# Delta-rule layer: ordering of the XF refill, and the copy-out of the product blocks to n_dram shared between the SP and ACT queues

A Trainium2 kernel in raw Bass, reviewed for correctness before it was run.

## The reference

~~~python
import numpy as np
import jax
import jax.numpy as jnp
def _softmax(x, axis=-1):
    return jax.nn.softmax(x, axis=axis)
def _gelu(x):
    return jax.nn.gelu(x, approximate=True)
def _silu(x):
    return jax.nn.silu(x)
def _sigmoid(x):
    return jax.nn.sigmoid(x)
def _layernorm(x, axis=-1, eps=1e-05):
    m = jnp.mean(x, axis=axis, keepdims=True)
    v = jnp.var(x, axis=axis, keepdims=True)
    return (x - m) / jnp.sqrt(v + eps)
def _scatter_add(tgt, idx, src, axis=0):
    return tgt.at[idx].add(src)
def _segment_sum(src, seg, n):
    return jax.ops.segment_sum(src, seg, n)
kernel_name = 'mk_prb_d1_jaxref_r8_8d8976'
def setup_inputs(seed: int=0):
    np.random.seed(seed)
    _w = jnp.asarray
    def _L0_attn_setup():
        import jax, jax.numpy as jnp
        import numpy as np
        B, T, DM, H, DH = (4, 256, 128, 16, 64)
        DI = H * DH
        CLIP = 1.0
        LN_EPS = 1e-05
        key = jax.random.key(seed)
        ks = jax.random.split(key, 9)
        def xav(k, shape):
            lim = float(np.sqrt(6.0 / (shape[0] + shape[1])))
            return jax.random.uniform(k, shape, jnp.float32, -lim, lim)
        def kai(k, shape):
            lim = float(1.0 / np.sqrt(shape[1]))
            return jax.random.uniform(k, shape, jnp.float32, -lim, lim)
        return {'x': jax.random.normal(ks[0], (B, T, DM), jnp.float32), 'Wq': xav(ks[1], (DI, DM)), 'Wk': xav(ks[2], (DI, DM)), 'Wv': xav(ks[3], (DI, DM)), 'Wa': kai(ks[4], (DI, DM)), 'ba': jnp.full((DI,), 3.0, jnp.float32), 'Wb': kai(ks[5], (H, DM)), 'bb': jnp.zeros((H,), jnp.float32), 'Wg': kai(ks[6], (H, DM)), 'bg': jnp.zeros((H,), jnp.float32), 'WaR': kai(ks[7], (DI, DM)), 'baR': jnp.full((DI,), 3.0, jnp.float32), 'Wo': xav(ks[8], (DM, DI)), 'ln_w': jnp.ones((DM,), jnp.float32), 'ln_b': jnp.zeros((DM,), jnp.float32)}
    _L0_attn_in = _L0_attn_setup()
    def _L0_ffn_setup():
        import jax, jax.numpy as jnp
        import numpy as np
        D_IN, D_HID = (128, 512)
        def _ternary(key, shape):
            return jax.random.randint(key, shape, -1, 2).astype(jnp.float32)
        def _tlin(x, w, s):
            return jnp.einsum('bsi,oi->bso', x, w) * s
        key = jax.random.key(seed)
        ks = jax.random.split(key, 12)
        inv = lambda fan: 1.0 / np.sqrt(fan).astype(np.float32)
        return {'x': jax.random.normal(ks[0], (4, 256, D_IN), dtype=jnp.float32), 'w1_w': _ternary(ks[1], (D_HID, D_IN)), 'w1_s': jax.random.uniform(ks[2], (D_HID,), dtype=jnp.float32) * inv(D_IN), 'w2_w': _ternary(ks[3], (D_HID, D_IN)), 'w2_s': jax.random.uniform(ks[4], (D_HID,), dtype=jnp.float32) * inv(D_IN), 'h1_w': _ternary(ks[5], (D_HID, D_HID)), 'h1_s': jax.random.uniform(ks[6], (D_HID,), dtype=jnp.float32) * inv(D_HID), 'h2_w': _ternary(ks[7], (D_HID, D_HID)), 'h2_s': jax.random.uniform(ks[8], (D_HID,), dtype=jnp.float32) * inv(D_HID), 'w3_w': _ternary(ks[9], (D_IN, D_HID)), 'w3_s': jax.random.uniform(ks[10], (D_IN,), dtype=jnp.float32) * inv(D_HID)}
    _L0_ffn_in = _L0_ffn_setup()
    _d = {'L0_attn_x': _L0_attn_in['x'], 'L0_attn_Wq': _L0_attn_in['Wq'], 'L0_attn_Wk': _L0_attn_in['Wk'], 'L0_attn_Wv': _L0_attn_in['Wv'], 'L0_attn_Wa': _L0_attn_in['Wa'], 'L0_attn_ba': _L0_attn_in['ba'], 'L0_attn_Wb': _L0_attn_in['Wb'], 'L0_attn_bb': _L0_attn_in['bb'], 'L0_attn_Wg': _L0_attn_in['Wg'], 'L0_attn_bg': _L0_attn_in['bg'], 'L0_attn_WaR': _L0_attn_in['WaR'], 'L0_attn_baR': _L0_attn_in['baR'], 'L0_attn_Wo': _L0_attn_in['Wo'], 'L0_attn_ln_w': _L0_attn_in['ln_w'], 'L0_attn_ln_b': _L0_attn_in['ln_b'], 'L0_ffn_w1_w': _L0_ffn_in['w1_w'], 'L0_ffn_w1_s': _L0_ffn_in['w1_s'], 'L0_ffn_w2_w': _L0_ffn_in['w2_w'], 'L0_ffn_w2_s': _L0_ffn_in['w2_s'], 'L0_ffn_h1_w': _L0_ffn_in['h1_w'], 'L0_ffn_h1_s': _L0_ffn_in['h1_s'], 'L0_ffn_h2_w': _L0_ffn_in['h2_w'], 'L0_ffn_h2_s': _L0_ffn_in['h2_s'], 'L0_ffn_w3_w': _L0_ffn_in['w3_w'], 'L0_ffn_w3_s': _L0_ffn_in['w3_s']}
    _x0 = _d['L0_attn_x']
    _d['L0_attn_x'] = jax.random.normal(jax.random.fold_in(jax.random.key(seed), 1), (16, 256, 128), dtype=_x0.dtype)
    del _x0
    return _d
def reference(L0_attn_x, L0_attn_Wq, L0_attn_Wk, L0_attn_Wv, L0_attn_Wa, L0_attn_ba, L0_attn_Wb, L0_attn_bb, L0_attn_Wg, L0_attn_bg, L0_attn_WaR, L0_attn_baR, L0_attn_Wo, L0_attn_ln_w, L0_attn_ln_b, L0_ffn_w1_w, L0_ffn_w1_s, L0_ffn_w2_w, L0_ffn_w2_s, L0_ffn_h1_w, L0_ffn_h1_s, L0_ffn_h2_w, L0_ffn_h2_s, L0_ffn_w3_w, L0_ffn_w3_s):
    def _L0_attn_ref(x, Wq, Wk, Wv, Wa, ba, Wb, bb, Wg, bg, WaR, baR, Wo, ln_w, ln_b):
        import jax, jax.numpy as jnp
        import numpy as np
        B, T, DM, H, DH = (4, 256, 128, 16, 64)
        DI = H * DH
        CLIP = 1.0
        LN_EPS = 1e-05
        Bs, Ts, _ = x.shape
        residual = x
        mu = jnp.mean(x, -1, keepdims=True)
        var = jnp.mean((x - mu) ** 2, -1, keepdims=True)
        xn = (x - mu) / jnp.sqrt(var + LN_EPS) * ln_w + ln_b
        q = (xn @ Wq.T).reshape(Bs, Ts, H, DH)
        k = (xn @ Wk.T).reshape(Bs, Ts, H, DH)
        v = (xn @ Wv.T).reshape(Bs, Ts, H, DH)
        alpha = jax.nn.sigmoid(xn @ Wa.T + ba).reshape(Bs, Ts, H, DH)
        aR = jax.nn.sigmoid(xn @ WaR.T + baR).reshape(Bs, Ts, H, DH)
        beta = jax.nn.sigmoid(xn @ Wb.T + bb)
        gamma = jax.nn.sigmoid(xn @ Wg.T + bg)
        tm = lambda a: jnp.moveaxis(a, 1, 0)
        xs = (tm(q), tm(k), tm(v), tm(alpha), tm(aR), tm(beta), tm(gamma))
        S0 = jnp.zeros((Bs, H, DH, DH), x.dtype)
        def step(carry, inp):
            S, R = carry
            q_t, k_t, v_t, a_t, aR_t, b_t, g_t = inp
            kn = k_t / jnp.maximum(jnp.linalg.norm(k_t, axis=-1, keepdims=True), 1e-12)
            pred = jnp.einsum('bhji,bhj->bhi', S, kn)
            r = jnp.clip(v_t - pred, -CLIP, CLIP)
            S = a_t[..., None] * S
            kp = jnp.einsum('bhd,bhde->bhe', kn, S)
            S = S + b_t[..., None, None] * kn[..., None] * (v_t - kp)[..., None, :]
            o = jnp.einsum('bhji,bhj->bhi', S, q_t)
            R = aR_t[..., None] * R
            kpR = jnp.einsum('bhd,bhde->bhe', kn, R)
            R = R + g_t[..., None, None] * kn[..., None] * (r - kpR)[..., None, :]
            o = o + jnp.einsum('bhji,bhj->bhi', R, q_t)
            return ((S, R), o)
        _, os = jax.lax.scan(step, (S0, S0), xs)
        out = jnp.moveaxis(os, 0, 1).reshape(Bs, Ts, DI) @ Wo.T
        return out + residual
    def _L0_ffn_ref(x, w1_w, w1_s, w2_w, w2_s, h1_w, h1_s, h2_w, h2_s, w3_w, w3_s):
        import jax, jax.numpy as jnp
        import numpy as np
        D_IN, D_HID = (128, 512)
        def _ternary(key, shape):
            return jax.random.randint(key, shape, -1, 2).astype(jnp.float32)
        def _tlin(x, w, s):
            return jnp.einsum('bsi,oi->bso', x, w) * s
        h = jax.nn.silu(_tlin(x, w1_w, w1_s)) * _tlin(x, w2_w, w2_s)
        h = jax.nn.gelu(_tlin(h, h1_w, h1_s), approximate=False)
        h = jax.nn.gelu(_tlin(h, h2_w, h2_s), approximate=False)
        return _tlin(h, w3_w, w3_s)
    x = L0_attn_x
    xn = _layernorm(x, axis=-1)
    x = x + _L0_attn_ref(xn, L0_attn_Wq, L0_attn_Wk, L0_attn_Wv, L0_attn_Wa, L0_attn_ba, L0_attn_Wb, L0_attn_bb, L0_attn_Wg, L0_attn_bg, L0_attn_WaR, L0_attn_baR, L0_attn_Wo, L0_attn_ln_w, L0_attn_ln_b) + _L0_ffn_ref(xn, L0_ffn_w1_w, L0_ffn_w1_s, L0_ffn_w2_w, L0_ffn_w2_s, L0_ffn_h1_w, L0_ffn_h1_s, L0_ffn_h2_w, L0_ffn_h2_s, L0_ffn_w3_w, L0_ffn_w3_s)
    return x
_drawn_inputs = setup_inputs
def setup_inputs(seed=0):
    import zlib
    import numpy as np
    out = dict(_drawn_inputs(seed))
    spreads = {'L0_attn_ba': (3.0, 0.2),
     'L0_attn_bb': (0.0, 0.1),
     'L0_attn_bg': (0.0, 0.1),
     'L0_attn_baR': (3.0, 0.2),
     'L0_attn_ln_w': (1.0, 0.2),
     'L0_attn_ln_b': (0.0, 0.1)}
    factors = {}
    for name, (base, spread) in spreads.items():
        noise = np.random.default_rng([zlib.crc32(name.encode()), seed]).standard_normal(out[name].shape)
        drawn = base * np.exp(spread * noise) if base else spread * noise
        out[name] = jnp.asarray(drawn.astype(out[name].dtype))
    for name, factor in factors.items():
        out[name] = (out[name] * factor).astype(out[name].dtype)
    return out
~~~

## The kernel before

This version failed with a data race:

~~~text
RaceCondition: Single-core race (core 0)
WRITE(XF) without proper synchronization with prior op READ(XF) which is DVE instruction #3012, but this WRITE is only synchronized with DVE instructions through #3011. The current op is SDMA packets on HWDGE queue of SP (qSPDynamicHW) engines 0,1,2,3,4,5,6,7,8,9,10,11,12,13,14,15 (#1325 on engine 0).
Prior Instruction I-45806 : DVE StreamTranspose wait:S[ry_ps]>=244 out=[dt.float32@Zf0_set:[[1024, 128], [1, 1024]]] in=[dt.float32@XF_set:[[1024, 128], [1, 1024]]]  update:S[zt]++1
Current Instruction I-2183 :  SP DMACopy wait:S[nx0]>=63 out=[dt.float32@XF_set:[[1024, 32], [64, 16], [1, 32]]] in=[dt.float32@x_dram_set+65536:[[32, 32], [1024, 16], [1, 32]]] queue=qSPDynamicHW mode=Copy oob_is_err=True cce_op=AluOpType.bypass single_packet=False ant_dge_precooked=True  update:S[x_in]+=16
~~~

Parts that the change does not touch are left out, as marked.

~~~python
import math
from contextlib import ExitStack
import numpy as np
import concourse.bass as bass
from concourse import mybir
F32 = mybir.dt.float32
I32 = mybir.dt.int32
ALU = mybir.AluOpType
ACT = mybir.ActivationFunctionType
AX = mybir.AxisListType
P = 128
B, T, DM = 16, 256, 128
H, DH = 16, 64
DI = H * DH
HID = 512
NBLK = B * T // P
QD = H // 4
NQ = B * QD
LAST = NQ - 1
C = 64
NCH = T // C
SUB = 32
MID = SUB // 2 - 1
BASE = 16
NM = 2 * NCH * 2
RING = 4
EPS = 1e-5
NORM_MIN2 = 1e-24
NORM_SHIFT = 20
EXP_MAX = 180.0
FFN_TOK = 512
GROUPS = B * T // FFN_TOK
LANE_STEPS = 2 * (BASE - 1) + 1
OPS = 6
WCOLS = 5 * 256
KF_S, QF_S, KP_S, KF_R, QF_R = range(5)
M_ID, M_BD, M_TRI, M_Z0, M_Z1 = 0, 128, 256, 448, 480
NCONST = 512
SEMAPHORES = {
# ... lines 40 to 51 left out
    "x_zeroed": "x_dram holds zeros",
    "w_loaded": "projection weights", "wo_loaded": "rows of Wo", "beta_in": "beta and gamma of the quad on all partitions (2 DMAs)",
    "k_ps": "k in PSUM", "q_ps": "q in PSUM", "a_ps": "S's decay gate in PSUM", "n2_ps": "squared norms", "r_ps": "R's decay gate in PSUM",
    "v_ps": "v in PSUM, tokens on partitions", "k_sq": "squares of k", "q_sb": "q in SBUF", "ea_sb": "exp(-z) of S", "er_sb": "exp(-z) of R",
# ... lines 56 to 62 left out
    "kend": "k decayed to the chunk's end", "kT_ps": "turned in PSUM (2)", "kT_sb": "turned in SBUF (2)",
    "pr_ps": "products in PSUM (6 a quad)", "pr_sb": "masked in SBUF (6 a quad)",
    "n_out": "N's diagonal blocks in DRAM (8 DMAs a quad)", "n_in": "one block a lane (2 DMAs)",
    "lane_step": "GpSimd's steps of the substitution (LANE_STEPS a quad)",
    "x_out": "inverses of 16 in DRAM (2 DMAs)", "x_in": "on their blocks (4 DMAs)", "zt": "turned",
    "nx0": "N X in PSUM, level 0", "p0_sb": "negated in SBUF", "zd0": "times Z in PSUM", "z0": "Z's 32-blocks complete",
    "xc": "turned", "nx1": "N X in PSUM, level 1", "p1_sb": "negated in SBUF", "zd1": "times Z in PSUM", "z1": "Z complete",
# ... lines 70 to 88 left out
def delta_rule_layer(nc, x, win, woT, wbg_in, bbg_in, nb_in, lnw, lnb,
                     w1T, w2T, h1T, h2T, w3T, s1, s2, sh1, sh2, s3, consts, out):
    ctx = ExitStack()
    with ctx:
        def sb(name, cols, dt=F32, rows=P):
            return ctx.enter_context(nc.sbuf_tensor(name, [rows, cols], dt))
        bank = [ctx.enter_context(nc.psum_tensor(f"bank{i}", [P, 512], F32)) for i in range(8)]
        s = {name: ctx.enter_context(nc.semaphore(name)) for name in SEMAPHORES}
# ... lines 97 to 109 left out
        with ExitStack() as pa:
            def sa(name, cols):
                return pa.enter_context(nc.sbuf_tensor(name, [P, cols], F32))
# ... lines 113 to 130 left out
        with ExitStack() as pb:
            def sbb(name, cols, rows=P):
                return pb.enter_context(nc.sbuf_tensor(name, [rows, cols], F32))
            def ring(name, n, cols):
                return [sbb(f"{name}{i}", cols) for i in range(n)]
            wt = sbb("wt", WCOLS)
            wo = ring("wo", 2, 2 * DM)
# ... lines 138 to 155 left out
            KQF = ring("KQF", RING, 5 * 2 * (T - C))
# ... lines 157 to 159 left out
            AS = ring("AS", 3, NCH * 2 * 3 * C)
            AR = ring("AR", 3, NCH * 2 * 2 * C)
# ... lines 162 to 165 left out
            XF = sbb("XF", NM * C)
# ... lines 167 to 178 left out
            oS = sbb("oS", 2 * T)
        n_dram = nc.dram_tensor("n_dram", (2, 4, NM, SUB, SUB), F32).ap()
        x_dram = nc.dram_tensor("x_dram", (2, 4, NM, SUB, SUB), F32).ap()
        beta_dram = nc.dram_tensor("beta_dram", (2 * H, B * T), F32).ap()
        acc_dram = nc.dram_tensor("acc_dram", (P, B * T), F32).ap()
        PA0, PA1, PR0, PR1, IV, SB, RB, OB = bank
        hd = [slice(h * DH, (h + 1) * DH) for h in range(2)]
        def kqf(n, kind, p, c):
            o = (kind * 2 + p) * (T - C) + (c - 1) * C
            return KQF[n % RING][:, o:o + C]
        def prod(n, y, c, p, kind):
            o = ((c * 2 + p) * (3 - y) + kind) * C
            return (AS, AR)[y][n % 3][:, o:o + C]
        def zf(n, y, c, p):
            m = y * 2 * NCH + c * 2 + p
            return Zf[n % 2][:, m * C:(m + 1) * C]
        def pc(t, p):
            return t[:, p * DH:(p + 1) * DH]
        def on(n):
            return 0 <= n <= LAST
        def need(eng, name, value):
            if value > 0:
                eng.wait_ge(s[name], value)
        @block.sync
        def _(sp):
            sp.dma_start(xa[:, :].rearrange("p (n m) -> p n m", n=NBLK), x.rearrange("(n p) m -> p n m", p=P)).then_inc(s["ld_x"], 16)
            sp.dma_start(cst[:, :], consts).then_inc(s["ld_const"], 16)
            sp.dma_start(lnp[:, 0:1], lnw).then_inc(s["ld_small"], 16)
            sp.dma_start(lnp[:, 1:2], lnb).then_inc(s["ld_small"], 16)
            sp.dma_start(wbg[:, :], wbg_in).then_inc(s["ld_small"], 16)
            sp.dma_start(bbg[0:2 * H, :], bbg_in).then_inc(s["ld_small"], 16)
            sp.dma_start(nba[:, :], nb_in).then_inc(s["ld_small"], 16)
            sp.dma_start(w1[:, :], w1T).then_inc(s["ld_ffn"], 16)
            sp.dma_start(w2[:, :], w2T).then_inc(s["ld_ffn"], 16)
            sp.dma_start(v3(hw1[:, :], 4), h1T.rearrange("(k p) n -> p k n", p=P)).then_inc(s["ld_ffn"], 16)
            sp.dma_start(v3(hw2[:, :], 4), h2T.rearrange("(k p) n -> p k n", p=P)).then_inc(s["ld_ffn"], 16)
            sp.dma_start(v3(w3[:, :], 4), w3T.rearrange("(k p) n -> p k n", p=P)).then_inc(s["ld_ffn"], 16)
            for i, w in enumerate((s1, s2, sh1, sh2)):
                sp.dma_start(sc[:, 4 * i:4 * i + 4], w).then_inc(s["ld_ffn"], 16)
            sp.dma_start(s3b[:, :], s3.partition_broadcast(P)).then_inc(s["ld_ffn"], 16)
            sp.wait_ge(s["bg_ready"], 8)
            sp.dma_start(beta_dram, btab[0:2 * H, :]).then_inc(s["bg_out"], 16)
            sp.wait_ge(s["ffn_added"], GROUPS + 1)
            sp.dma_start(acc_dram, acc[:, :]).then_inc(s["acc_out"], 16)
            sp.wait_ge(s["bg_out"], 16)
            sp.wait_ge(s["ready"], 2)
            sp.dma_start(x_dram.rearrange("r e m a b -> (r e m) (a b)"), XF[:, :]).then_inc(s["x_zeroed"], 16)
            def load_weights(n):
                need(sp, "v_ps", n)
                sp.dma_start(wt[:, :], win[(n % QD) * P:(n % QD + 1) * P, :]).then_inc(s["w_loaded"], 16)
            def load_beta(n):
                need(sp, "kb", n)
                for h in range(2):
                    src = beta_dram.rearrange("(g h r) t -> g h r t", g=QD, h=2)[n % QD, h][:, (n // QD) * T:(n // QD + 1) * T]
                    sp.dma_start(v3(beta[hd[h], :], 4), src.partition_broadcast(DH)).then_inc(s["beta_in"], 16)
            def load_wo(n):
                need(sp, "out_ps", n - 1)
                sp.dma_start(v3(wo[n % 2][:, :], 2), woT[(n % QD) * 2 * P:(n % QD + 1) * 2 * P, :].rearrange("(p r) m -> r p m", p=2)).then_inc(s["wo_loaded"], 16)
            def lanes_out(n):
                need(sp, "lane_step", (n + 1) * LANE_STEPS)
                need(sp, "x_in", (n - 1) * 4 * 16)
                if n == 0:
                    sp.wait_ge(s["x_zeroed"], 16)
                half_lanes = 4 * NM
                for j in range(2):
                    blk = slice(j * BASE, (j + 1) * BASE)
                    sp.dma_start(x_dram[n % 2].rearrange("e m a b -> (e m) a b")[:, blk, blk],
                                 v3(lane_x[j * half_lanes:(j + 1) * half_lanes, :], BASE)).then_inc(s["x_out"], 16)
                need(sp, "x_out", (n + 1) * 2 * 16)
                need(sp, "nx0", n)
                for e in range(4):
                    i = e % 2
                    sp.dma_start(v3(XF[e * SUB:(e + 1) * SUB, :], NM)[:, :, i * SUB:(i + 1) * SUB],
                                 x_dram[n % 2, e].rearrange("m a b -> a m b")).then_inc(s["x_in"], 16)
            def blocks_out(n, y):
                need(sp, "pr_sb", OPS * n + (NCH, OPS)[y])
                if y == 0:
                    need(sp, "n_in", (n - 1) * 2 * 16)
                for e in range(4):
                    quad, cols = slice(e * SUB, (e + 1) * SUB), slice(e % 2 * SUB, (e % 2 + 1) * SUB)
                    src = (AS, AR)[y][n % 3][quad, :].rearrange("p (m k t) -> p m k t", m=2 * NCH, t=C)[:, :, 0, cols]
                    sp.dma_start(n_dram[n % 2, e, y * 2 * NCH:(y + 1) * 2 * NCH].rearrange("m s t -> s m t"), src).then_inc(s["n_out"], 16)
            def lanes_in(n):
                need(sp, "n_out", (n + 1) * 8 * 16)
                need(sp, "lane_step", n * LANE_STEPS)
                half_lanes = 4 * NM
                for j in range(2):
                    blk = slice(j * BASE, (j + 1) * BASE)
                    sp.dma_start(v3(lane_n[j * half_lanes:(j + 1) * half_lanes, :], BASE),
                                 n_dram[n % 2].rearrange("e m s t -> (e m) s t")[:, blk, blk]).then_inc(s["n_in"], 16)
            def load_acc(b):
                need(sp, "acc_out", 16)
                need(sp, "stored", (b - 1) * 16)
                sp.dma_start(rows[b % 2][:, :], acc_dram[:, b * T:(b + 1) * T]).then_inc(s["acc_in"], 16)
            def store_acc(b):
                need(sp, "acc_add", QD * (b + 1))
                sp.dma_start(out[b * T:(b + 1) * T, :].rearrange("(n p) m -> p n m", p=P), v3(rows[b % 2][:, :], 2)).then_inc(s["stored"], 16)
            def body(k):
                if on(k + 1):
                    lanes_out(k + 1)
                if on(k):
                    load_wo(k)
                    if k % QD == 0:
                        load_acc(k // QD)
                if on(k + 2):
                    blocks_out(k + 2, 0)
                    blocks_out(k + 2, 1)
                    lanes_in(k + 2)
                if on(k + 4):
                    load_weights(k + 4)
                    load_beta(k + 4)
                if on(k - 1) and (k - 1) % QD == QD - 1:
                    store_acc((k - 1) // QD)
            load_weights(0)
            load_beta(0)
            for k in range(-3, LAST + 2):
                body(k)
            sp.wait_ge(s["stored"], B * 16)
        @block.tensor
        def _(pe):
            pe.wait_ge(s["ld_const"], 16)
            for norm, (src, sem, val) in enumerate(((xc, s["xn_ready"], 1), (sq, s["norm_done"], 1))):
                pe.wait_ge(sem, val)
                for gr in range(8):
                    if norm:
                        pe.wait_ge(s["xnT_sb"], gr + 1)
                    for j in range(4):
                        n = 4 * gr + j
                        ins = pe.transpose(bank[gr][:, j * P:(j + 1) * P], src[:, n * P:(n + 1) * P], ident)
                    ins.then_inc(s["xnT_ps"], 1)
            pe.wait_ge(s["xnT_sb"], 16)
            pe.wait_ge(s["ld_small"], 16 * 5)
            for n in range(8):
                pe.matmul(bank[n][0:2 * H, :], wbg[:, :], xhT[:, n * 512:(n + 1) * 512], start=True, stop=True).then_inc(s["bg_ps"], 1)
            pe.wait_ge(s["ld_ffn"], 16 * 10)
            pe.wait_ge(s["bg_ready"], 8)
            with pe.Fori(0, GROUPS) as gi:
                for o in range(4):
                    if o >= 2:
                        pe.wait_ge(s["h1_sb"], gi * 4 + (o - 1))
                    pe.matmul(bank[2 * (o % 2)][:, :], w1[:, o * P:(o + 1) * P], xnT[:, bass.ds(gi * FFN_TOK, FFN_TOK)], start=True, stop=True)
                    pe.matmul(bank[2 * (o % 2) + 1][:, :], w2[:, o * P:(o + 1) * P], xnT[:, bass.ds(gi * FFN_TOK, FFN_TOK)], start=True, stop=True).then_inc(s["up_ps"], 1)
                for o in range(4):
                    if o == 0:
                        pe.wait_ge(s["ffn_added"], gi + 1)
                    if o >= 2:
                        pe.wait_ge(s["g1_sb"], gi * 4 + (o - 1))
                    for k in range(4):
                        if o == 0:
                            pe.wait_ge(s["h1_sb"], gi * 4 + k + 1)
                        ins = pe.matmul(bank[4 + o % 2][:, :], hw1[:, k * HID + o * P:k * HID + (o + 1) * P], hA[:, k * FFN_TOK:(k + 1) * FFN_TOK], start=(k == 0), stop=(k == 3))
                    ins.then_inc(s["g1_ps"], 1)
                for o in range(4):
                    if o >= 2:
                        pe.wait_ge(s["g2_sb"], gi * 4 + (o - 1))
                    for k in range(4):
                        if o == 0:
                            pe.wait_ge(s["g1_sb"], gi * 4 + k + 1)
                        ins = pe.matmul(bank[6 + o % 2][:, :], hw2[:, k * HID + o * P:k * HID + (o + 1) * P], hB[:, k * FFN_TOK:(k + 1) * FFN_TOK], start=(k == 0), stop=(k == 3))
                    ins.then_inc(s["g2_ps"], 1)
                for tb in range(4):
                    for k in range(4):
                        if tb == 0:
                            pe.wait_ge(s["g2_sb"], gi * 4 + k + 1)
                        ins = pe.matmul(bank[4][:, tb * P:(tb + 1) * P], hA[:, k * FFN_TOK + tb * P:k * FFN_TOK + (tb + 1) * P], w3[:, k * DM:(k + 1) * DM], start=(k == 0), stop=(k == 3))
                ins.then_inc(s["down_ps"], 1)
            pe.wait_ge(s["ready"], 2)
            def xh(n):
                return xhT[:, (n // QD) * T:(n // QD + 1) * T]
            def wcol(kind, p):
                return wt[:, kind * 256 + p * P:kind * 256 + (p + 1) * P]
            def project_kq(n):
                need(pe, "w_loaded", (n + 1) * 16)
                need(pe, "kT_sb", 2 * (n - 1))
                need(pe, "kn", n)
                need(pe, "vt_sb", n)
                for p in range(2):
# ... lines 356 to 374 left out
            def project_v(n):
                need(pe, "n2_cl", n + 1)
                for c in range(NCH):
                    for h in range(2):
                        ins = pe.matmul(PA1[hd[h], c * P:(c + 1) * P], xh(n)[:, c * C:(c + 1) * C], wt[:, 4 * 256 + h * P:4 * 256 + (h + 1) * P],
# ... lines 380 to 391 left out
            def products(n, g):
                y, chunks = (0, (g,)) if g < NCH else (1, (2 * (g - NCH), 2 * (g - NCH) + 1))
                kinds, kq_first = (3, 0) if y == 0 else (2, 3)
                dst = (PR0, PR1)[g % 2]
                need(pe, "kq", n + 1)
                need(pe, "kdiag", n + 1)
                need(pe, "kfar", n + 1)
                need(pe, "pr_sb", OPS * n + g - 1)
                for ci, c in enumerate(chunks):
                    for p in range(2):
                        m = (y * 2 + p) * NCH + c
                        o = (ci * 2 + p) * kinds * C
                        for i in range(2):
# ... lines 405 to 409 left out
            def level0_nx(n):
                need(pe, "x_in", (n + 1) * 4 * 16)
                need(pe, "pr_sb", OPS * (n + 1))
                need(pe, "z1", n)
                need(pe, "acc_add", n - 1)
                for y in range(2):
                    for c in range(NCH):
                        for p in range(2):
                            m = y * 2 * NCH + c * 2 + p
                            for e in range(4):
                                r = slice(e * SUB, (e + 1) * SUB)
                                ins = pe.matmul(IV[r, m * BASE:(m + 1) * BASE], prod(n, y, c, p, 0)[r, e % 2 * SUB:(e % 2 + 1) * SUB],
                                                XF[r, m * C + e % 2 * SUB:m * C + e % 2 * SUB + BASE], start=True, stop=True)
                ins.then_inc(s["nx0"], 1)
            def level0_zd(n):
                need(pe, "p0_sb", n + 1)
                need(pe, "zt", n + 1)
                for m in range(NM):
                    for e in range(4):
                        r = slice(e * SUB, (e + 1) * SUB)
                        o = m * C + e % 2 * SUB + BASE
                        ins = pe.matmul(IV[e * SUB:e * SUB + BASE, 256 + m * BASE:256 + (m + 1) * BASE], P0[r, m * BASE:(m + 1) * BASE],
                                        Zf[n % 2][r, o:o + BASE], start=True, stop=True)
                ins.then_inc(s["zd0"], 1)
            def level1_nx(n):
                need(pe, "xc", n + 1)
                for y in range(2):
                    for c in range(NCH):
                        for p in range(2):
                            m = y * 2 * NCH + c * 2 + p
                            for h in range(2):
                                r, t = slice(h * C, h * C + SUB), slice(h * C + SUB, (h + 1) * C)
                                ins = pe.matmul(IV[t, m * SUB:(m + 1) * SUB], prod(n, y, c, p, 0)[r, SUB:C], Xc[r, m * SUB:(m + 1) * SUB],
                                                start=True, stop=True)
                ins.then_inc(s["nx1"], 1)
            def level1_zd(n):
                need(pe, "p1_sb", n + 1)
                for m in range(NM):
                    for h in range(2):
                        r, t = slice(h * C, h * C + SUB), slice(h * C + SUB, (h + 1) * C)
                        ins = pe.matmul(IV[r, m * SUB:(m + 1) * SUB], P1[t, m * SUB:(m + 1) * SUB], Zf[n % 2][t, m * C + SUB:(m + 1) * C],
                                        start=True, stop=True)
# ... lines 452 to 641 left out
        def _(dve):
# ... lines 643 to 655 left out
            mean, var, std, rstd = (st[:, i * NBLK:(i + 1) * NBLK] for i in range(4))
            for i, (src, cen, dst) in enumerate(((xa, xc, xc), (xc, sq, sq))):
                link(dve.tensor_reduce(mean, n3(src), axis=AX.X, op=ALU.add))
                link(dve.tensor_scalar(mean, mean, 1.0 / DM, None, ALU.mult))
                dve.tensor_tensor(n3(cen), n3(src), bc(mean), ALU.subtract).then_inc(s["x_ready"], 1)
                dve.wait_ge(s["x_ready"], i + 1)
                dve.wait_ge(s["xc_sq"], i + 1)
# ... lines 663 to 687 left out
            dve.memset(rst[:, :], 1.0)
            for t in AS + AR:
                dve.memset(t[:, :], 0.0)
            dve.drain().then_inc(s["zeroed"], 1)
# ... lines 692 to 710 left out
            def running_sums(n, y):
                need(dve, ("ls_sb", "lr_sb")[y], n + 1)
                if y == 0:
                    need(dve, "e_full", n)
                    need(dve, "dfar", n)
                o = slice(y * 2 * T, (y + 1) * 2 * T)
                dve.tensor_tensor_scan(cum[:, o], rst[:, :], dk[:, o], 0.0, ALU.mult, ALU.add).then_inc(s["cum"], 1)
            def from_anchors(n):
# ... lines 719 to 729 left out
            def own_half(n):
                need(dve, "e_k", n + 1)
                need(dve, "kb", n + 1)
                need(dve, "pr_ps", OPS * n)
                need(dve, "kend", n)
                dve.tensor_tensor(v4(Kt[:, :], NM, 3)[:, :, 0:3:2, :], v4(ek[:, 0:4 * T], NM, 2), v4(kb[:, :], NM, 2), ALU.mult).then_inc(s["kdiag"], 1)
            def operands_k(n):
                need(dve, "e_rel", n + 1)
                need(dve, "kn", n + 1)
                need(dve, "pr_ps", OPS * n)
                dve.tensor_tensor(v3(kq[:, :], 5)[:, 0:4:3, :], v3(erel[:, :], 2), both(kn), ALU.mult).then_inc(s["kk"], 1)
            def operands_q(n):
# ... lines 742 to 747 left out
            def mask_products(n, g):
                need(dve, "pr_ps", OPS * n + g + 1)
                src = (PR0, PR1)[g % 2]
                if g < NCH:
                    dst, kinds, reps = AS[n % 3][:, g * 6 * C:(g + 1) * 6 * C], 3, 2
                else:
                    dst, kinds, reps = AR[n % 3][:, (g - NCH) * 8 * C:(g - NCH + 1) * 8 * C], 2, 4
                mask = cst[:, M_TRI:M_TRI + kinds * C].bitcast(I32).unsqueeze(1).to_broadcast([P, reps, kinds * C])
                dve.copy_predicated(v3(dst, reps), mask, v3(src[:, 0:reps * kinds * C], reps)).then_inc(s["pr_sb"], 1)
            def turn_inverse(n):
                need(dve, "x_in", (n + 1) * 4 * 16)
                need(dve, "ry_ps", 4 * (n - 1))
                dve.transpose(Zf[n % 2][:, :], XF[:, :]).then_inc(s["zt"], 1)
            def level0(n):
                need(dve, "zd0", n + 1)
                need(dve, "zt", n + 1)
                mask = v3(cst[:, M_Z0:M_Z0 + SUB].bitcast(I32), 2).unsqueeze(1).to_broadcast([P, NM, 2, BASE])
                src = v3(IV[:, 256:512], NM).unsqueeze(2).to_broadcast([P, NM, 2, BASE])
                zv = Zf[n % 2][:, :].rearrange("p (m i e t) -> p m i e t", m=NM, i=2, e=2)[:, :, :, 1, :]
                dve.copy_predicated(zv, mask, src).then_inc(s["z0"], 1)
            def turn_level0(n):
                need(dve, "z0", n + 1)
# ... lines 770 to 778 left out
            def s_state(n, c):
# ... lines 780 to 782 left out
                else:
                    need(dve, "ss_sb", 3 * n + c)
                    need(dve, "e_full", n + 1)
                    for p in range(2):
                        ins = dve.scalar_tensor_tensor(out=pc(Sst[(c + 1) % 2], p), in0=pc(Sst[c % 2], p), scalar=dec[n % RING][:, p * NCH + c:p * NCH + c + 1],
                                                       in1=SB[:, 2 * P + p * DH:2 * P + (p + 1) * DH], op0=ALU.mult, op1=ALU.add)
                    ins.then_inc(s["ss_sb"], 1)
# ... lines 790 to 798 left out
            def r_state(n, c):
# ... lines 800 to 802 left out
                else:
                    need(dve, "rs_sb", 3 * n + c)
                    for p in range(2):
                        o = (2 + p) * NCH + c
                        ins = dve.scalar_tensor_tensor(out=pc(Rst[(c + 1) % 2], p), in0=pc(Rst[c % 2], p), scalar=dec[n % RING][:, o:o + 1],
                                                       in1=RB[:, 2 * P + p * DH:2 * P + (p + 1) * DH], op0=ALU.mult, op1=ALU.add)
# ... lines 809 to 893 left out
        def _(pool):
# ... lines 895 to 918 left out
            def far_half(n):
                need(pool, "e_k", n + 1)
                need(pool, "kb", n + 1)
                need(pool, "pr_ps", OPS * n)
                need(pool, "kend", n)
                pool.tensor_tensor(v3(Kt[:, :], NM)[:, :, SUB:2 * SUB], v3(ek[:, 4 * T:6 * T], NM), v3(kb[:, :], NM)[:, :, 0:SUB], ALU.mult).then_inc(s["kfar"], 1)
            def to_end(n):
                need(pool, "kdiag", n + 1)
                need(pool, "kfar", n + 1)
                need(pool, "kT_ps", 2 * n)
                pool.tensor_tensor(v4(kend[:, :], 4, 3), v4(Kt[:, :], 4, NCH)[:, :, 0:3, SUB:],
                                   v3(ek[:, 6 * T:], 4)[:, :, 0:3].unsqueeze(3).to_broadcast([P, 4, 3, C]), ALU.mult).then_inc(s["kend"], 1)
            def small_inverses(n):
                L = P
                done = n * LANE_STEPS
                need(pool, "x_out", n * 2 * 16)
                pool.tensor_copy(lane_x[:, :], lane_id[:, :]).then_inc(s["lane_step"], 1)
                need(pool, "n_in", (n + 1) * 2 * 16)
                xv = v3(lane_x[:, :], BASE)
                for m in range(BASE - 1):
# ... lines 939 to 965 left out
        def _(act):
            def stats(i, src, dst):
                act.wait_ge(s["x_ready"], i + 1)
                act.activation(dst[:, :], src[:, :], ACT.Square).then_inc(s["xc_sq"], 1)
                act.wait_ge(s["stat_ready"], i + 1)
                act.activation(st[:, 2 * NBLK:3 * NBLK], st[:, NBLK:2 * NBLK], ACT.Sqrt, bias=small[:, 2:3]).then_inc(s["rstd_sq"], 1)
# ... lines 972 to 983 left out
                act.activation(btab[0:2 * H, n * 512:(n + 1) * 512], bank[n][0:2 * H, :], ACT.Sigmoid, bias=bbg[0:2 * H, :]).then_inc(s["bg_ready"], 1)
            act.wait_ge(s["ld_ffn"], 16 * 10)
            with act.Fori(0, GROUPS) as gi:
                for o in range(4):
                    act.wait_ge(s["up_ps"], gi * 4 + o + 1)
                    act.activation(silu[:, o * FFN_TOK:(o + 1) * FFN_TOK], bank[2 * (o % 2)][:, :], ACT.Silu, scale=sc[:, o:o + 1]).then_inc(s["silu_sb"], 1)
                for o in range(4):
                    act.wait_ge(s["g1_ps"], gi * 4 + o + 1)
                    act.activation(hB[:, o * FFN_TOK:(o + 1) * FFN_TOK], bank[4 + o % 2][:, :], ACT.Gelu, scale=sc[:, 8 + o:9 + o]).then_inc(s["g1_sb"], 1)
                for o in range(4):
                    act.wait_ge(s["g2_ps"], gi * 4 + o + 1)
                    act.activation(hA[:, o * FFN_TOK:(o + 1) * FFN_TOK], bank[6 + o % 2][:, :], ACT.Gelu, scale=sc[:, 12 + o:13 + o]).then_inc(s["g2_sb"], 1)
            act.wait_ge(s["ready"], 2)
            act.wait_ge(s["nba"], 1)
            def squares(n):
                need(act, "k_ps", n + 1)
                act.activation(ksq[:, :], PA0[:, :], ACT.Square).then_inc(s["k_sq"], 1)
            def copy_q(n):
                need(act, "q_ps", n + 1)
                need(act, "kq", n)
                need(act, "kfull", n)
                act.activation(q[:, :], PA1[:, :], ACT.Copy).then_inc(s["q_sb"], 1)
            def gate(n, y):
                need(act, ("a_ps", "r_ps")[y], n + 1)
                if y == 0:
                    need(act, "kq", n)
                    need(act, "kfull", n)
                for p in range(2):
                    col = (n % QD) * 4 + y * 2 + p
                    ins = act.activation(ea[:, (y * 2 + p) * T:(y * 2 + p + 1) * T], PA1[:, p * T:(p + 1) * T], ACT.Exp, scale=-1.0, bias=nba[:, col:col + 1])
                ins.then_inc(s[("ea_sb", "er_sb")[y]], 1)
            def log_decay(n, y):
                need(act, ("cl_s", "cl_r")[y], n + 1)
                o = slice(y * 2 * T, (y + 1) * 2 * T)
                act.activation(dk[:, o], ea[:, o], ACT.Ln, bias=small[:, 0:1]).then_inc(s[("ls_sb", "lr_sb")[y]], 1)
            def norms(n):
                need(act, "n2_cl", n + 1)
                act.activation(n2[:, :], n2[:, :], ACT.Ln, scale=float(2 ** NORM_SHIFT)).then_inc(s["rn_ln"], 1)
                need(act, "rn_ln", n + 1)
                act.activation(n2[:, :], n2[:, :], ACT.Exp, scale=-0.5, bias=small[:, 1:2]).then_inc(s["rn_sb"], 1)
            def copy_v(n):
                need(act, "v_ps", n + 1)
                need(act, "sr_sub", 4 * (n - RING + 1))
                act.activation(vt[n % RING][:, :], PA1[:, :], ACT.Copy).then_inc(s["vt_sb"], 1)
            def from_begin(n):
                need(act, "cum", 2 * n + 2)
                need(act, "kfull", n)
                need(act, "rs_sb", 3 * (n - RING + 1))
                act.activation(dec[n % RING][:, :], v3(cum[:, :], NM)[:, :, C - 1], ACT.Exp, scale=-1.0)
                act.activation(v3(efull[:, :], 4), v3(cum[:, :], 4)[:, :, C:], ACT.Exp, scale=-1.0).then_inc(s["e_full"], 1)
            def from_anchor(n):
                need(act, "dm", n + 1)
                need(act, "kq", n)
                act.activation(erel[:, :], dk[:, 0:4 * T], ACT.Exp, scale=-1.0).then_inc(s["e_rel"], 1)
            def to_anchor(n):
                need(act, "dfar", n + 1)
                need(act, "kdiag", n)
                need(act, "kend", n)
                act.activation(ek[:, :], dk[:, :], ACT.Exp).then_inc(s["e_k"], 1)
            def copy_kend(n):
                need(act, "rs_ps", 3 * (n - RING + 1))
                for y in range(2):
                    need(act, "kT_ps", 2 * n + y + 1)
                    act.activation(kendT[n % RING][:, y * 2 * (T - C):(y + 1) * 2 * (T - C)], (PA0, PA1)[y][:, 0:2 * (T - C)], ACT.Copy).then_inc(s["kT_sb"], 1)
            def level0(n):
                need(act, "nx0", n + 1)
                act.activation(P0[:, :], IV[:, 0:NM * BASE], ACT.Copy, scale=-1.0).then_inc(s["p0_sb"], 1)
            def level1(n):
                need(act, "nx1", n + 1)
                act.activation(P1[:, :], IV[:, :], ACT.Copy, scale=-1.0).then_inc(s["p1_sb"], 1)
            def s_solved(n, c):
                need(act, "sy_ps", 4 * n + c + 1)
                act.activation(yS[c % 2][:, :], SB[:, P:2 * P], ACT.Copy).then_inc(s["sy_sb"], 1)
            def r_solved(n, c):
                need(act, "ry_ps", 4 * n + c + 1)
                act.activation(yR[c % 2][:, :], RB[:, P:2 * P], ACT.Copy).then_inc(s["ry_sb"], 1)
            def copy_out(n):
                need(act, "o_ps", n + 1)
                need(act, "out_ps", n)
                act.activation(oS[:, :].rearrange("p (r c t) -> p c r t", r=2, c=NCH), v4(OB[:, :], NCH, 2), ACT.Copy).then_inc(s["o_sb"], 1)
            def body(k):
                a, b, l, d, e = on(k + 3), on(k + 2), on(k + 1), on(k), on(k - 1)
                if a:
                    squares(k + 3)
                if e:
                    copy_out(k - 1)
                if a:
                    copy_q(k + 3)
                if d:
                    s_solved(k, 0)
                if a:
                    gate(k + 3, 0)
                    gate(k + 3, 1)
                if d:
                    r_solved(k, 0)
                if a:
                    log_decay(k + 3, 0)
                    log_decay(k + 3, 1)
                if d:
                    s_solved(k, 1)
                if a:
                    norms(k + 3)
                    from_begin(k + 3)
                if d:
                    r_solved(k, 1)
                if a:
                    from_anchor(k + 3)
                if d:
                    s_solved(k, 2)
                if a:
                    to_anchor(k + 3)
                    copy_v(k + 3)
                if l:
                    level0(k + 1)
                if d:
                    r_solved(k, 2)
                if b:
                    copy_kend(k + 2)
                if d:
                    s_solved(k, 3)
                if l:
                    level1(k + 1)
                if d:
                    r_solved(k, 3)
            for k in range(-3, LAST + 2):
                body(k)
def kernel(**inputs):
    import concourse.bacc as _bacc
    from concourse import mybir as _mybir
    from concourse.bass_utils import run_bass_kernel_spmd as _run
    a = {k.removeprefix("L0_"): np.asarray(w) for k, w in inputs.items()}
    arrays = {
        "x": a["attn_x"].reshape(B * T, DM),
        "win": np.concatenate(
            [a[f"attn_{w}"].reshape(QD, 4 * DH, DM).transpose(0, 2, 1) for w in ("Wq", "Wk", "Wa", "WaR")]
            + [a["attn_Wv"].reshape(QD, 2, 2, DH, DM).transpose(0, 4, 2, 1, 3).reshape(QD, DM, 4 * DH)], axis=2).reshape(QD * DM, WCOLS),
        "woT": a["attn_Wo"].T,
        "wbg": np.stack([a["attn_Wb"], a["attn_Wg"]]).reshape(2, QD, 2, 2, DM).transpose(4, 1, 3, 0, 2).reshape(DM, 2 * H),
        "bbg": np.stack([a["attn_bb"], a["attn_bg"]]).reshape(2, QD, 2, 2).transpose(1, 3, 0, 2).reshape(2 * H, 1),
        "nb": np.stack([a["attn_ba"].reshape(QD, 2, P), a["attn_baR"].reshape(QD, 2, P)], axis=1).transpose(3, 0, 1, 2).reshape(P, 4 * QD),
        "lnw": a["attn_ln_w"].reshape(DM, 1), "lnb": a["attn_ln_b"].reshape(DM, 1),
        "w1T": a["ffn_w1_w"].T, "w2T": a["ffn_w2_w"].T, "h1T": a["ffn_h1_w"].T, "h2T": a["ffn_h2_w"].T,
        "w3T": a["ffn_w3_w"].T,
        **{n: a[k].reshape(HID // P, P).T for n, k in (("s1", "ffn_w1_s"), ("s2", "ffn_w2_s"), ("sh1", "ffn_h1_s"), ("sh2", "ffn_h2_s"))},
        "s3": a["ffn_w3_s"],
        "consts": constant_tiles().reshape(P, NCONST),
    }
    nc = _bacc.Bacc("TRN2", target_bir_lowering=False, num_devices=1)
    feed, args = {}, []
    for name, w in arrays.items():
        w = np.ascontiguousarray(w)
        feed[f"in_{name}"] = w
        args.append(nc.dram_tensor(f"in_{name}", w.shape, _mybir.dt.from_np(w.dtype), kind="ExternalInput").ap())
    out = nc.dram_tensor("out_y", (B * T, DM), F32, kind="ExternalOutput").ap()
    delta_rule_layer(nc, *args, out)
    r = _run(nc, [feed], core_ids=[0])
    return r.results[0]["out_y"].reshape(B, T, DM)
~~~

## The change

The refill of XF for a quad now also waits until the vector engine has transposed the previous quad's XF, which closes the reported race. The copy of N's diagonal blocks to DRAM is split by state. SP still sends the AS half as soon as its four masks are done, and ACT's DMA queue sends the AR half after the sixth. Both halves count into `n_out`, so the lane load still waits for eight DMAs a quad, while SP issues fewer of them.

~~~diff
--- before.py
+++ after.py
@@ -245,20 +245,20 @@
                     sp.dma_start(x_dram[n % 2].rearrange("e m a b -> (e m) a b")[:, blk, blk],
                                  v3(lane_x[j * half_lanes:(j + 1) * half_lanes, :], BASE)).then_inc(s["x_out"], 16)
                 need(sp, "x_out", (n + 1) * 2 * 16)
                 need(sp, "nx0", n)
+                need(sp, "zt", n)
                 for e in range(4):
                     i = e % 2
                     sp.dma_start(v3(XF[e * SUB:(e + 1) * SUB, :], NM)[:, :, i * SUB:(i + 1) * SUB],
                                  x_dram[n % 2, e].rearrange("m a b -> a m b")).then_inc(s["x_in"], 16)
-            def blocks_out(n, y):
-                need(sp, "pr_sb", OPS * n + (NCH, OPS)[y])
-                if y == 0:
-                    need(sp, "n_in", (n - 1) * 2 * 16)
+            def blocks_out(n):
+                need(sp, "pr_sb", OPS * n + NCH)
+                need(sp, "n_in", (n - 1) * 2 * 16)
                 for e in range(4):
                     quad, cols = slice(e * SUB, (e + 1) * SUB), slice(e % 2 * SUB, (e % 2 + 1) * SUB)
-                    src = (AS, AR)[y][n % 3][quad, :].rearrange("p (m k t) -> p m k t", m=2 * NCH, t=C)[:, :, 0, cols]
-                    sp.dma_start(n_dram[n % 2, e, y * 2 * NCH:(y + 1) * 2 * NCH].rearrange("m s t -> s m t"), src).then_inc(s["n_out"], 16)
+                    src = AS[n % 3][quad, :].rearrange("p (m k t) -> p m k t", m=2 * NCH, t=C)[:, :, 0, cols]
+                    sp.dma_start(n_dram[n % 2, e, 0:2 * NCH].rearrange("m s t -> s m t"), src).then_inc(s["n_out"], 16)
             def lanes_in(n):
                 need(sp, "n_out", (n + 1) * 8 * 16)
                 need(sp, "lane_step", n * LANE_STEPS)
                 half_lanes = 4 * NM
@@ -280,10 +280,9 @@
                     load_wo(k)
                     if k % QD == 0:
                         load_acc(k // QD)
                 if on(k + 2):
-                    blocks_out(k + 2, 0)
-                    blocks_out(k + 2, 1)
+                    blocks_out(k + 2)
                     lanes_in(k + 2)
                 if on(k + 4):
                     load_weights(k + 4)
                     load_beta(k + 4)
@@ -1050,8 +1049,15 @@
                 act.activation(P0[:, :], IV[:, 0:NM * BASE], ACT.Copy, scale=-1.0).then_inc(s["p0_sb"], 1)
             def level1(n):
                 need(act, "nx1", n + 1)
                 act.activation(P1[:, :], IV[:, :], ACT.Copy, scale=-1.0).then_inc(s["p1_sb"], 1)
+            def blocks_out(n):
+                need(act, "pr_sb", OPS * (n + 1))
+                need(act, "n_in", (n - 1) * 2 * 16)
+                for e in range(4):
+                    quad, cols = slice(e * SUB, (e + 1) * SUB), slice(e % 2 * SUB, (e % 2 + 1) * SUB)
+                    src = AR[n % 3][quad, :].rearrange("p (m k t) -> p m k t", m=2 * NCH, t=C)[:, :, 0, cols]
+                    act.dma_start(n_dram[n % 2, e, 2 * NCH:4 * NCH].rearrange("m s t -> s m t"), src).then_inc(s["n_out"], 16)
             def s_solved(n, c):
                 need(act, "sy_ps", 4 * n + c + 1)
                 act.activation(yS[c % 2][:, :], SB[:, P:2 * P], ACT.Copy).then_inc(s["sy_sb"], 1)
             def r_solved(n, c):
@@ -1085,8 +1091,10 @@
                     norms(k + 3)
                     from_begin(k + 3)
                 if d:
                     r_solved(k, 1)
+                if b:
+                    blocks_out(k + 2)
                 if a:
                     from_anchor(k + 3)
                 if d:
                     s_solved(k, 2)
~~~

## The check

The check is the build for the chip, then a run in the instruction-level simulator with its race detector on. The run must end, and the outputs must be finite and agree with the reference within bounds. The ways it can end:

A. it passes
B. a data race: two accesses to the same memory (SBUF, PSUM or DRAM) that nothing orders, a PSUM bank conflict among them
C. a semaphore race: a wait that different increments can meet, or an increment or clear that is not ordered with a wait and can change what the wait sees
D. deadlock or hang: instructions wait on each other for ever, whether the build finds the cycle, the simulator stops, or the run times out
E. NaN or inf turns up in an output or on the way
F. wrong values: finite, but they differ from the reference by more than the check allows
G. a read of memory that was never written or still holds another tile's data, or an access out of bounds
H. the build refuses the kernel: no space, an operand or instruction that the hardware rules do not allow, or a check of the builder such as low-precision accumulation
I. the chip stops the program with an error

## The review, before the run

**XF.** DVE's `turn_inverse(n-1)` reads XF and SP's `lanes_out(n)` overwrites it. `need(sp, "zt", n)` is met only after transposes 0..n-1, so the reported pair (quads 62 and 63) is ordered. PE's reads stay guarded by `nx0`. The new wait closes no cycle. `turn_inverse(n-1)` needs `x_in` from `lanes_out(n-1)`, which SP issued a body earlier, and an older `ry_ps`.

**AR.** ACT waits `pr_sb >= OPS * (n + 1)`, so all six masks are written before the read. AR[n % 3] is rewritten at n+3. By then DVE has passed `turn_inverse(n)`, which depends on `n_out`, `n_in`, `lane_step` and `x_in` of n. Safe if the `n_out` wait means what it says.

**n_dram.** SP writes blocks 0:8 and ACT writes 8:16, and NM is 16, so the halves are disjoint and complete. Each queue waits `n_in >= (n-1)*32` before reusing slot n % 2. `lanes_in(n-1)` is issued only after `small_inverses(n-2)` consumed the earlier `n_in`, so that wait is unambiguous.

**Counts.** 4 SP + 4 ACT DMAs at 16 give 128 a quad, and `lanes_in` waits `(n + 1) * 8 * 16`. The totals agree for all 64 quads. Shapes, strides and dtypes match the old code, and ACT may issue plain HWDGE copies.

**n_out, the least trusted place.** One semaphore now has two producing queues. Before, SP issued all eight DMAs and waited for them before issuing the next quad's. Now ACT's `blocks_out(n+1)` must be ordered after SP's wait for n, or after all the DMAs that this wait counts. Otherwise ACT's 64 increments for n+1 can stand in for SP's 64 of n. The Trainium skill's "DMA: Bandwidth & Descriptors" warns of this hazard when DMAs in flight share a semaphore.

ACT's own waits do not give that order. `n_in >= n*32` covers only `lanes_in(n-1)`, and `pr_sb` concerns masks.

In steady state an indirect chain exists. SP issues `load_weights(n+2)` after `lanes_in(n)`. PE's projection of n+2 waits `w_loaded`. ACT's `squares(n+2)` waits `k_ps`, and it precedes `blocks_out(n+1)` in the same ACT body.

The chain needs quad n+2 to exist. For n = 62 there is no quad 64. In body 61 the `a` branch is off, and ACT reaches `blocks_out(63)` after `r_solved(61, 1)`. SP's wait is `n_out >= 63*128 = 8064`. It can formally be met by 62*128 = 7936 from earlier quads, 64 from ACT's quad 62 and 64 from ACT's quad 63, with SP's quad 62 still in flight.

Two things could still order it: PE running `level0_nx(62)` before `products(63, 5)` or before the solve of (61, 1), or Pool running `small_inverses(62)` before `far_half(63)`. Those bodies are not shown. The earlier race rules out DVE: SP had waited for mask 5 of quad 63 and still was not ordered with `turn_inverse(62)`, so that mask precedes the transpose. The same report appeared only where the next quad's front stage is missing, which shows the tail loses its incidental ordering.

**Deadlock.** ACT now blocks on all six masks before `from_anchor(k+3)` and `s_solved(k, 2)`. This hangs if PE or DVE places group 5 of k+2 behind anything needing those. The inputs of `products(k+2)` come from the previous body, and the placement looks chosen after the masks. It is unlikely but not closed by visible code.

**Numerics and initialisation.** Unchanged. The same bytes reach the same addresses, and AS and AR are zeroed before use.

A 0.37, B 0.08, C 0.40, D 0.11, E 0.005, F 0.01, G 0.005, H 0.015, I 0.005

Forecast: C

## The result

The version failed with a semaphore race.

~~~text
SemaphoreRace: Activation (I-55844) increments semaphore 173:n_out from 8064 to 8080 and is not ordered after SP (I-1891)'s wait for it >= 8064, which can be met by SP (I-1886) (incremented it to 7952), SP (I-1887) (incremented it to 7968), SP (I-1888) (incremented it to 7984), SP (I-1889) (incremented it to 8000), Activation (I-55800) (incremented it to 8016), Activation (I-55801) (incremented it to 8032), Activation (I-55802) (incremented it to 8048), Activation (I-55803) (incremented it to 8064) and also by SP (I-1887) (incremented it to 7968), SP (I-1888) (incremented it to 7984), SP (I-1889) (incremented it to 8000), Activation (I-55800) (incremented it to 8016), Activation (I-55801) (incremented it to 8032), Activation (I-55802) (incremented it to 8048), Activation (I-55803) (incremented it to 8064) and this update: on hardware the wait may pass after either.
~~~

## The repair

A later version passed the same check. Against the failing version:

~~~diff
--- before.py
+++ after.py
@@ -56,19 +56,19 @@
     "cl_s": "S's held in range", "cl_r": "R's held in range", "ls_sb": "log decays of S", "lr_sb": "log decays of R",
     "n2_cl": "squared norms held above the floor", "rn_ln": "their logarithms", "rn_sb": "one over the norms",
     "kn": "normed k", "cum": "running sums of log decays within a chunk (2)", "dm": "sums from the anchors",
     "dfar": "first halves' sums from the second anchor, and second anchor to chunk's end", "vt_sb": "v in SBUF",
     "e_rel": "decays from the anchor", "e_k": "decays to the anchor", "e_full": "decays from the chunk's begin, and of the chunk",
     "kb": "k times beta and gamma", "kdiag": "K^ of the own half", "kfar": "K^ of the first half for the second",
     "kk": "k's operands", "kq": "all operands of the products", "kf": "k against the state", "ea1": "one over S's gate", "kfull": "operands against the state",
     "kend": "k decayed to the chunk's end", "kT_ps": "turned in PSUM (2)", "kT_sb": "turned in SBUF (2)",
     "pr_ps": "products in PSUM (6 a quad)", "pr_sb": "masked in SBUF (6 a quad)",
-    "n_out": "N's diagonal blocks in DRAM (8 DMAs a quad)", "n_in": "one block a lane (2 DMAs)",
+    "n_out": "N's diagonal blocks of S in DRAM (4 DMAs a quad)", "n_out_r": "R's (4 DMAs)", "n_in": "one block a lane (2 DMAs)",
     "lane_step": "GpSimd's steps of the substitution (LANE_STEPS a quad)",
     "x_out": "inverses of 16 in DRAM (2 DMAs)", "x_in": "on their blocks (4 DMAs)", "zt": "turned",
     "nx0": "N X in PSUM, level 0", "p0_sb": "negated in SBUF", "zd0": "times Z in PSUM", "z0": "Z's 32-blocks complete",
     "xc": "turned", "nx1": "N X in PSUM, level 1", "p1_sb": "negated in SBUF", "zd1": "times Z in PSUM", "z1": "Z complete",
     "sw_ps": "what S foretells (3)", "sw_sb": "right-hand side (3)", "sy_ps": "solved (4)", "sy_sb": "in SBUF (4)",
     "ss_ps": "S's update (3)", "ss_sb": "S after the chunk (3)", "sp_ps": "predictions (4)", "sr_sub": "v less prediction (4)", "r_sb": "clipped (4)",
     "rw_ps": "what R foretells (3)", "rw_sb": "right-hand side (3)", "ry_ps": "solved (4)", "ry_sb": "in SBUF (4)",
     "rs_ps": "R's update (3)", "rs_sb": "R after the chunk (3)", "o_ps": "outputs in PSUM", "o_sb": "in SBUF",
     "out_ps": "output projection in PSUM", "acc_in": "the batch's rows of acc in SBUF", "acc_add": "projection added", "stored": "output in DRAM",
@@ -227,18 +227,19 @@
                 need(sp, "v_ps", n)
                 sp.dma_start(wt[:, :], win[(n % QD) * P:(n % QD + 1) * P, :]).then_inc(s["w_loaded"], 16)
             def load_beta(n):
                 need(sp, "kb", n)
                 for h in range(2):
                     src = beta_dram.rearrange("(g h r) t -> g h r t", g=QD, h=2)[n % QD, h][:, (n // QD) * T:(n // QD + 1) * T]
                     sp.dma_start(v3(beta[hd[h], :], 4), src.partition_broadcast(DH)).then_inc(s["beta_in"], 16)
             def load_wo(n):
                 need(sp, "out_ps", n - 1)
+                need(sp, "wo_loaded", n * 16)
                 sp.dma_start(v3(wo[n % 2][:, :], 2), woT[(n % QD) * 2 * P:(n % QD + 1) * 2 * P, :].rearrange("(p r) m -> r p m", p=2)).then_inc(s["wo_loaded"], 16)
             def lanes_out(n):
                 need(sp, "lane_step", (n + 1) * LANE_STEPS)
                 need(sp, "x_in", (n - 1) * 4 * 16)
                 if n == 0:
                     sp.wait_ge(s["x_zeroed"], 16)
                 half_lanes = 4 * NM
                 for j in range(2):
                     blk = slice(j * BASE, (j + 1) * BASE)
@@ -253,19 +254,20 @@
                                  x_dram[n % 2, e].rearrange("m a b -> a m b")).then_inc(s["x_in"], 16)
             def blocks_out(n):
                 need(sp, "pr_sb", OPS * n + NCH)
                 need(sp, "n_in", (n - 1) * 2 * 16)
                 for e in range(4):
                     quad, cols = slice(e * SUB, (e + 1) * SUB), slice(e % 2 * SUB, (e % 2 + 1) * SUB)
                     src = AS[n % 3][quad, :].rearrange("p (m k t) -> p m k t", m=2 * NCH, t=C)[:, :, 0, cols]
                     sp.dma_start(n_dram[n % 2, e, 0:2 * NCH].rearrange("m s t -> s m t"), src).then_inc(s["n_out"], 16)
             def lanes_in(n):
-                need(sp, "n_out", (n + 1) * 8 * 16)
+                need(sp, "n_out", (n + 1) * 4 * 16)
+                need(sp, "n_out_r", (n + 1) * 4 * 16)
                 need(sp, "lane_step", n * LANE_STEPS)
                 half_lanes = 4 * NM
                 for j in range(2):
                     blk = slice(j * BASE, (j + 1) * BASE)
                     sp.dma_start(v3(lane_n[j * half_lanes:(j + 1) * half_lanes, :], BASE),
                                  n_dram[n % 2].rearrange("e m s t -> (e m) s t")[:, blk, blk]).then_inc(s["n_in"], 16)
             def load_acc(b):
                 need(sp, "acc_out", 16)
                 need(sp, "stored", (b - 1) * 16)
@@ -1046,23 +1048,23 @@
                     act.activation(kendT[n % RING][:, y * 2 * (T - C):(y + 1) * 2 * (T - C)], (PA0, PA1)[y][:, 0:2 * (T - C)], ACT.Copy).then_inc(s["kT_sb"], 1)
             def level0(n):
                 need(act, "nx0", n + 1)
                 act.activation(P0[:, :], IV[:, 0:NM * BASE], ACT.Copy, scale=-1.0).then_inc(s["p0_sb"], 1)
             def level1(n):
                 need(act, "nx1", n + 1)
                 act.activation(P1[:, :], IV[:, :], ACT.Copy, scale=-1.0).then_inc(s["p1_sb"], 1)
             def blocks_out(n):
                 need(act, "pr_sb", OPS * (n + 1))
-                need(act, "n_in", (n - 1) * 2 * 16)
+                need(act, "n_in", n * 2 * 16)
                 for e in range(4):
                     quad, cols = slice(e * SUB, (e + 1) * SUB), slice(e % 2 * SUB, (e % 2 + 1) * SUB)
                     src = AR[n % 3][quad, :].rearrange("p (m k t) -> p m k t", m=2 * NCH, t=C)[:, :, 0, cols]
-                    act.dma_start(n_dram[n % 2, e, 2 * NCH:4 * NCH].rearrange("m s t -> s m t"), src).then_inc(s["n_out"], 16)
+                    act.dma_start(n_dram[n % 2, e, 2 * NCH:4 * NCH].rearrange("m s t -> s m t"), src).then_inc(s["n_out_r"], 16)
             def s_solved(n, c):
                 need(act, "sy_ps", 4 * n + c + 1)
                 act.activation(yS[c % 2][:, :], SB[:, P:2 * P], ACT.Copy).then_inc(s["sy_sb"], 1)
             def r_solved(n, c):
                 need(act, "ry_ps", 4 * n + c + 1)
                 act.activation(yR[c % 2][:, :], RB[:, P:2 * P], ACT.Copy).then_inc(s["ry_sb"], 1)
             def copy_out(n):
                 need(act, "o_ps", n + 1)
                 need(act, "out_ps", n)
~~~

## Which parts matter

Each of these was run through the same check:

- only the part of the repair at lines 1055 to 1055 (from `need(act, "n_in", (n - 1) * 2 * 16)`) of the failing version: failed with a semaphore race ("SemaphoreRace: PE (I-38129) waits for semaphore $133 wo_loaded >= 1008, which can be met by SP (I-1931) (incremented it to 1008) and also by SP (I-1933) (incremented it to 1024): on hardware the wait may pass after either.")
- the repair without its part at lines 236 to 236 (from `sp.dma_start(v3(wo[n % 2][:, :], 2), woT[(n % QD) * 2 * P:(n % QD + 1)`) of the failing version: failed with a semaphore race ("SemaphoreRace: PE (I-38193) waits for semaphore $133 wo_loaded >= 1008, which can be met by SP (I-1995) (incremented it to 1008) and also by SP (I-1997) (incremented it to 1024): on hardware the wait may pass after either.")
- the repair without its part at lines 262 to 262 (from `need(sp, "n_out", (n + 1) * 8 * 16)`) of the failing version: deadlocked ("DeadlockException: Deadlock detected! / simulate(): machine quiescent with 12 timeline(s) still parked — deadlock: /   core 0 I-2353: parked on SemWait { wait: SyncWait { sync_type: semaphore, id: 132, ant_name: Some("w_loaded"), wait_mode: sem_ge_imm, wait_value: Some(48), wait_reg: None }, receive_overhead_ns: 12 }")
- the repair without its part at lines 1055 to 1055 (from `need(act, "n_in", (n - 1) * 2 * 16)`) of the failing version: failed with a semaphore race ("SemaphoreRace: Activation (I-55971) increments semaphore 174:n_out_r from 4032 to 4048 and is not ordered after SP (I-2014)'s wait for it >= 4032, which can be met by Activation (I-55927) (incremented it to 3984), Activation (I-55928) (incremented it to 4000), Activation (I-55929) (incremented it to 4016), Activation (I-55930) (incremented it to 4032) and also by Activation (I-55928) (incremented it to 4000), Activation (I-55929) (incremented it to 4016), Activation (I-55930) (incremented it to 4032) and this update: on hardware the wait may pass after e")
- only the part of the repair at lines 65 to 65 (from `"n_out": "N's diagonal blocks in DRAM (8 DMAs a quad)", "n_in": "one b`) of the failing version: failed with a semaphore race, as before
- only the part of the repair at lines 236 to 236 (from `sp.dma_start(v3(wo[n % 2][:, :], 2), woT[(n % QD) * 2 * P:(n % QD + 1)`) of the failing version: failed with a semaphore race, as before

## Why

**The fault.** The change gave `n_out` two producing queues. SP's `blocks_out(n)` sends the AS half and ACT's new `blocks_out(n)` sends the AR half, and both end in `.then_inc(s["n_out"], 16)`. The only consumer is SP's `lanes_in(n)`, with `need(sp, "n_out", (n + 1) * 8 * 16)`. Before the change SP issued all eight DMAs, so its own program order kept quad n+1's increments behind its wait for quad n. ACT's DMAs have no such order. Their waits are `pr_sb >= OPS * (n + 1)`, which concerns masks, and `need(act, "n_in", (n - 1) * 2 * 16)`, which reaches only as far as `lanes_in(n-2)`.

**The arithmetic.** A wait for 8064 is 63 * 128, so it belongs to `lanes_in(62)`. Quads 0 to 61 leave 62 * 128 = 7936. SP's four DMAs of quad 62 count to 8000 (I-1886 to I-1889), and ACT's four count to 8064 (I-55800 to I-55803). I-55844, from 8064 to 8080, is ACT's first DMA of quad 63. Since nothing orders it after SP's wait, it can stand in for I-1886: seven DMAs of quad 62 plus this one also make 8064. The wait could then pass while the first AS DMA of quad 62 is still in flight.

**Why at the end.** In earlier trips an indirect chain gives the order. SP issues `load_weights(n + 2)` after `lanes_in(n)`, PE's `project_kq(n + 2)` waits on `w_loaded`, and ACT's `squares(n + 2)` waits on `k_ps`. ACT runs `squares` before `blocks_out(n + 1)` in the same body. For n = 62 there is no quad 64, so the chain is missing. The increment of `k_ps` lies in lines left out, but the first report falling at 8064 fits this account.

**What removes it.** The line is `need(act, "n_in", n * 2 * 16)`. For quad 63 it asks for 2016, which means both DMAs of `lanes_in(62)` have landed. SP issues those only after its `n_out` wait, so ACT's increments now follow that wait. `lanes_in(63)` cannot meet the 2016 early, because it needs ACT's quad 63 blocks first. This is a real ordering and a cure.

The runs decide it. With only that line, and `n_out` still shared, the `n_out` report disappears and the next complaint is about `wo_loaded`. That run had already reached `load_wo(63)` (increment to 1024), which SP issues after its last `n_out` wait. With everything except that line, the same race returns on `n_out_r` at 4032 = 63 * 64.

**What does not.** Splitting off `n_out_r` is therefore not the cure. Line 65 alone changes nothing. Line 262 only keeps the waits in step with the split. Without it, SP waits in `lanes_in(0)` for 128 while quad 0 supplies 64 on `n_out`. The next increments come from `blocks_out(1)`, later on the same queue. `load_weights(2)` also stands behind that wait, which matches the parked wait for `w_loaded` 48.

**A second race.** `need(sp, "wo_loaded", n * 16)` mends a separate race of the same kind. PE's wait for 1008 = 63 * 16 could be helped along by `load_wo(63)`, because `need(sp, "out_ps", n - 1)` lets that load start before `load_wo(62)` is known to have landed. Both partial runs that lack this line but have line 1055 fail there. The line makes each load wait for the one before it.

**Not settled.** Lines 236 and 1055 together, without the split, should be enough (not run). The `load_wo` lines are older than this change, but no run shows whether the earlier version had the `wo_loaded` race, since it stopped at XF first.

## On a chip

The hazard is real on a chip in form: `lanes_in(62)` could read quad 60's blocks still in `n_dram[0]` and give finite wrong results, because a counting semaphore does not say whose increments it holds. The Trainium skill's page "DMA: Bandwidth & Descriptors" says a DMA's engines add to the count separately, and that two DMAs in flight on one semaphore were seen to leave stale data. Whether ACT's quad 63 DMAs would ever run that early is not shown.

## The review in hindsight

The review forecast C and named the fault to the quad. The deciding step was to ask what orders ACT's next increments after SP's wait, and to answer that ACT's own waits do not: "`n_in >= n*32` covers only `lanes_in(n-1)`, and `pr_sb` concerns masks." It then found the indirect chain through `load_weights`, `squares` and `blocks_out`, and saw that it needs quad n+2. That led to n = 62 and the value 8064, and the tool printed that value.

It also used the earlier XF report well, to show that DVE's last mask precedes `turn_inverse(62)` and so gives no order.

One gap remains. It never looked at `wo_loaded`, where `need(sp, "out_ps", n - 1)` lets two loads be in flight on one semaphore. PE's wait is in lines left out, and the first failure did not depend on it.

## What to carry to other kernels

When part of a group of DMAs moves to another queue, the program order that kept the next round's increments behind the consumer's wait is lost. For each producing queue, find program order or a wait that proves, ahead of its next increments, that the consumer has passed its previous wait or that all the DMAs counted by that wait have landed. Giving each queue its own semaphore does not replace that wait: here the split without that wait raced again. Check the last trips separately, where the front stages of later quads are switched off and the ordering they gave by accident disappears.
